# A change to a kernel

A Trainium2 kernel in raw Bass. Each change is traced through the code before it is run; then its result is given, and at the end why.

## The inputs

From the reference program:

~~~python
kernel_name = 'mk_gps_d1_gnn_r8_6ba634'
~~~

The reference program's inputs, by name, type and shape:

~~~text
x: float32 [6250, 256]
src: int32 [200000]
dst: int32 [200000]
L0_gnn_W_l: float32 [256, 256]
L0_gnn_b_l: float32 [256]
L0_gnn_W_r: float32 [256, 256]
L0_gnn_W_ln: float32 [256, 256]
L0_mix_w_qkv: float32 [256, 768]
L0_mix_b_qkv: float32 [768]
L0_mix_kln_g: float32 [32]
L0_mix_kln_b: float32 [32]
L0_mix_vln_g: float32 [32]
L0_mix_vln_b: float32 [32]
L0_mix_w1: float32 [256, 256]
L0_mix_b1: float32 [256]
L0_mix_w2: float32 [256, 256]
L0_mix_b2: float32 [256]
L0_ffn_Wr: float32 [256, 8]
L0_ffn_W1s: float32 [256, 1024]
L0_ffn_b1s: float32 [1024]
L0_ffn_W2s: float32 [1024, 256]
L0_ffn_b2s: float32 [256]
L0_ffn_W1p: float32 [8, 256, 1024]
L0_ffn_b1p: float32 [8, 1024]
L0_ffn_W2p: float32 [8, 1024, 256]
L0_ffn_b2p: float32 [8, 256]
~~~

## The kernel

This version passes the check below. Parts that the changes do not touch are left out, as marked.

~~~python
import concourse.bass as bass
from concourse import mybir
from contextlib import ExitStack
F32 = mybir.dt.float32
I16 = mybir.dt.int16
I32 = mybir.dt.int32
U32 = mybir.dt.uint32
ALU = mybir.AluOpType
ACT = mybir.ActivationFunctionType
AX = mybir.AxisListType.X
RMAX = bass.bass_isa.ReduceOp.max
IND = bass.IndirectOffsetOnAxis
ds = bass.ds
P = 128
NODES, D = 6250, 256
# ... lines 16 to 18 left out
KD = D // P
U = 7
# ... lines 21 to 28 left out
HEADS, HC = 8, 32
NH2 = 2 * HEADS
F = 1024
KF = F // P
E, TOPK = 8, 2
AHEAD = 2
PADROWS = NP + P
# ... lines 36 to 42 stand in the diff
REST = NT * TOPK - 2 * PAIRS
STEPS = (REST * P + E * (P - 1)) // P
STEPS += STEPS % 2
LIST = 32
assert STEPS + AHEAD <= LIST
EPS = 1e-5
XCH = 7
BY_ACT = 4
RW = D + 2
def node_steps(eng, p_r, begin, step, plain):
    touched = eng.alloc_register("touched")
    eng.reg_mov(p_r, 0)
    def both(edges):
        with eng.If_lt(p_r, 1):
            step(0, edges, second=False)
        with eng.Else():
            step(eng.snap(p_r, min_val=1, max_val=NT - 1), edges)
        eng.reg_add(p_r, p_r, 1)
# ... lines 61 to 67 left out
    p = eng.snap(p_r, min_val=0, max_val=NT - 1)
    with eng.Fori(p, NT):
        both(None)
    step(NT, None, first=False)
class Word:
    def __init__(self, eng, row, most, name="word"):
        self.eng, self.row, self.most = eng, row, most
        self.word = eng.alloc_register(name)
    def look_up(self, it):
        self.eng.reg_mov(self.word, self.eng.value_load(self.row[:, ds(NI - it, 1)], min_val=0, max_val=self.most))
    def now(self):
        return self.eng.snap(self.word, min_val=0, max_val=self.most)
class Own:
    def __init__(self, eng, sem, ready):
        self.eng, self.sem, self.ready = eng, sem, ready
        self.done = eng.alloc_register("own_done")
        eng.reg_mov(self.done, 0)
    def mark(self, ins):
        ins.then_inc(self.sem, 1)
        self.eng.reg_add(self.done, self.done, 1)
# ... lines 88 to 90 left out
    def step(self, ins, constant_wait=False):
        ins.then_inc(self.sem, 1)
        self.eng.reg_add(self.done, self.done, 1)
        if constant_wait:
            self.eng.wait_ge(*self.ready)
        self.eng.wait_ge(self.sem, self.done)
def gps_layer(nc, x, idx, dst, wl, bl, wr, wln, wkv, bkv, wq, bq, kvg, kvb, w1, b1, w2, b2, wrt,
              w1s, b1s, w2s, b2s, w1p, b1p, w2p, b2p, ident, triu, valid, iota, tcol, eoff,
              hmask, slot0, out):
    ctx = ExitStack()
    with ctx:
        def sb(name, shape, dt=F32):
            return ctx.enter_context(nc.sbuf_tensor(name, shape, dt))
# ... lines 104 to 108 left out
        slot_d = nc.dram_tensor("slot_d", [SLOTS, RW], F32, kind="Internal").ap()
# ... lines 110 to 114 left out
        iota_s = sb("iota_s", [P, P])
# ... lines 116 to 141 left out
        ring = [region[:, NT * D + b * U * RW:][:, 0:U * RW].rearrange("p (u d) -> p u d", d=RW) for b in range(RING)]
        at = 0
        w1p_s, w2p_s = [], []
        for h in range(2):
            w1p_s.append(region[:, at:at + KD * F].rearrange("p (k f) -> p k f", f=F))
            w2p_s.append(region[:, at + KD * F:at + 2 * KD * F].rearrange("p (j d) -> p j d", d=D))
            at += 2 * KD * F
        hid2_s = region[:, at:at + 2 * F].rearrange("p (j t) -> p j t", t=BOTH)
        at += 2 * F
        b2p_s = region[:, at:at + E * D].rearrange("p (e d) -> p e d", d=D)
        b1p_s = region[:, at + E * D:at + E * (D + KF)].rearrange("p (e j) -> p e j", j=KF)
# ... lines 153 to 159 left out
        idx_s = [sb(f"idx_s{b}", [P, U], I32) for b in range(RING)]
        onehot = sb("onehot", [P, 2, U, P])
        NS = NG + 2
        span_s = sb("span_s", [1, 2 * NS], I32)
        word_s = sb("word_s", [1, 3, NI + 1], I32)
        tile_i = onehot[:, :, :, :].rearrange("p a b c -> p (a b c)")[:, 0:2 * NS].bitcast(I32)
        xg_s, yg_s, gb2_s = ([late[:, (2 * i + h) * RW:][:, 0:RW] for h in range(2)] for i in range(3))
        yg_s, gb2_s = ([a[:, 0:D] for a in b] for b in (yg_s, gb2_s))
        tick_s = [late[0:1, 6 * RW + h * KF:][:, 0:KF] for h in range(4)]
        pad_s = late[:, 7 * RW:8 * RW]
        stok_s = [sb(f"stok_s{h}", [P, 1], I32) for h in range(2)]
        gate_s = [sb(f"gate_s{h}", [P, 1]) for h in range(2)]
        rows2_s = sb("rows2_s", [P, 2, RW])
        xfp_s = sb("xfp_s", [P, TOPK, RW])
        yg2_s = wkv_s[:, 0, :].rearrange("p (h d) -> p h d", d=D)
# ... lines 175 to 181 stand in the diff
        b1_h = [sb(f"b1_h{h}", [P, KF]) for h in range(2)]
        work = sb("work", [P, 4, 2 * D])
        flat = work[:, :, :].rearrange("p a b -> p (a b)")
        dst32_s = flat[:, 0:(NG + 2) * U].bitcast(I32)
        ext_s = flat[:, (NG + 2) * U:][:, 0:2 * NS]
        extr_s = onehot[:, :, :, :].rearrange("p a b c -> p (a b c)")[:, 2 * NS:4 * NS]
# ... lines 188 to 212 left out
        oh_s = sb("oh_s", [P, TOPK, E])
        ohp_s = sb("ohp_s", [P, TOPK, E])
        sel_s = sb("sel_s", [P, E])
        base_s = sb("base_s", [P, E])
        rv_s = sb("rv_s", [P, 16])
        posi_s = sb("posi_s", [P, TOPK], I32)
# ... lines 219 to 222 left out
        tabi_s = late[0:1, tab_at + 4 * LIST:tab_at + 7 * LIST].bitcast(I32).rearrange("p (a b) -> p a b", b=LIST)
        bkv_s = act_s[0:1, :, :].rearrange("p a b -> p (a b)")
        nti_s = sb("nti_s", [1, 2, E], I32)
# ... lines 226 to 232 left out
        p_y = pb("p_y", [P, 2, D])
# ... lines 234 to 240 left out
        h_wide = [up_bank[j // 2 % 3][:, j % 2 * 2:j % 2 * 2 + 2, :].rearrange("p a b -> p (a b)") for j in range(KF)]
        h_one = [p_h[j // HALF][:, j % HALF, :] for j in range(KF)]
        y_bank = (p_y[:, 0, :], p_agg1[:, 0:D])
        WIDE, SEVERAL = 2 ** RING, 4 ** RING
        names = """wts const dstin xin xn nrm xna xnst aggz ext extr span own_dve
# ... lines 246 to 249 left out
            pick taken rows rin rb dt dtc dh dgl dy dyg dw1 dw2
            bp w1p0 w1p1 w2p0 w2p1 pads tok0 tok1 bias0 bias1 xg0 xg1 yt ytc yh ygl yy yg0 yg1 scat""".split()
        S = {n: sem(f"s_{n}") for n in names}
        s_row = [sem(f"s_row{b}") for b in range(RING)]
        block = ctx.enter_context(nc.Block())
        def rows(ap, t, n=P):
            return ap[ds(t * n, n), :]
# ... lines 257 to 260 left out
        loads = [(id_s[:, :], ident), (triu_s[:, :], triu), (valid_s[:, :], valid), (iota_s[:, :], iota),
# ... lines 262 to 272 left out
        def _(sp):
# ... lines 274 to 280 left out
            def load_idx(b, rev):
                sp.dma_start(idx_s[b][:, :], idx[ds(RING * rev + (RING - 1 - b), 1), :, :].squeeze(0)
# ... lines 283 to 291 left out
            sp.dma_start(out[NP:NP + P // 2, :], zero_s[0:P // 2, :]).then_inc(S["ost"], 16)
            sp.wait_ge(S["xnst"], 16 * (NT // XCH))
            sp.wait_ge(S["span"], 2)
            with sp.Fori(0, KI) as it:
                for b in range(RING):
                    next_idx(b, it, it * -1 + (NI - 2))
# ... lines 298 to 305 stand in the diff
            sp.reg_mov(unpaired, FIRST - 1)
            def look_up_pick():
# ... lines 308 to 332 stand in the diff
                    sp.wait_ge(S["x2"], p + 1)
                    sp.dma_start(xr_s[:, :], rows(x, t)).then_inc(S["xr"], 16)
                    sp.dma_start(xnr_s[:, :], rows(xn_d, t)).then_inc(S["xnr"], 16)
                if edges is not None:
                    plain(edges)
                if second and first:
                    if not isinstance(p, int):
                        with sp.If_lt(unpicked, p_r):
                            look_up_pick()
                            load_pair(p)
                if second and first:
                    sp.wait_ge(S["o"], p + 1)
                    sp.dma_start(rows(out, done), o_s[:, :]).then_inc(S["ost"], 16)
            rev_r = sp.alloc_register("next_rows")
            def plain(edges):
                rev = edges[0] * -1 + (NI - 1)
                sp.reg_mov(rev_r, sp.snap(rev - ((rev + 63) >> 6)))
                for b in range(RING):
                    next_idx(b, edges[0], sp.snap(rev_r, min_val=0, max_val=NI - 1))
# ... lines 352 to 356 left out
            p_r = sp.alloc_register("tile")
            node_steps(sp, p_r, lambda it: (it, word.now() >> RING), step, plain)
            flag, turned = sp.alloc_register("flag"), sp.alloc_register("turned")
            def load_weights(h, s):
                e = sp.value_load(tabi_s[0:1, 0, ds(s, 1)], min_val=0, max_val=E - 1)
                return (lambda: sp.dma_start(w1p_s[1 - h], w1p[ds(e, 1), :, :].squeeze(0).rearrange("(k p) f -> p k f", p=P)
                                             ).then_inc(S[f"w1p{h}"], 16),
                        lambda: sp.dma_start(w2p_s[1 - h], w2p[ds(e, 1), :, :].squeeze(0).rearrange("(j p) d -> p j d", p=P)
                                             ).then_inc(S[f"w2p{h}"], 16))
            def load_rows(h, s):
                o = sp.value_load(tabi_s[0:1, 1, ds(s, 1)], min_val=0, max_val=SLOTS - P)
                sp.dma_start(xg_s[h], slot_d[ds(o, P), :]).then_inc(S[f"xg{h}"], 16)
            sp.wait_ge(S["padi"], 1)
            for e in range(E):
                o = sp.value_load(pad_i[0:1, e:e + 1], min_val=0, max_val=SLOTS - P)
# ... lines 372 to 385 stand in the diff
            sp.dma_start(rows(out, 0), o_s[:, :]).then_inc(S["ost"], 16)
            with sp.Fori(0, STEPS // 2) as it:
                for h in range(2):
                    s = 2 * it + h
                    o = sp.value_load(tabi_s[0:1, 1, ds(s + AHEAD, 1)], min_val=0, max_val=SLOTS - P)
                    same = sp.value_load(tabi_s[0:1, 2, ds(s + AHEAD, 1)], min_val=0, max_val=1)
                    sp.reg_mov(turned, sp.snap(s + 1))
                    sp.wait_ge(S[f"tok{h}"], it + 1)
                    sp.wait_ge(S["yt"], turned)
                    sp.dma_start(xg_s[h], slot_d[ds(o, P), :]).then_inc(S[f"xg{h}"], 16)
                    sp.reg_mov(flag, same)
                    with sp.If_lt(flag, 1):
                        first, second = load_weights(h, s + AHEAD)
# ... lines 399 to 402 left out
                    with sp.Else():
                        sp.wait_ge(S["yh"], s * KF + KF)
                        sp.dma_start(tick_s[h], w1p[0, 0:1, 0:KF]).then_inc(S[f"w1p{h}"], 16)
                        sp.wait_ge(S["yy"], s + 1)
                        sp.dma_start(tick_s[2 + h], w1p[0, 0:1, 0:KF]).then_inc(S[f"w2p{h}"], 16)
            for h in range(2):
                sp.wait_ge(S[f"w1p{h}"], 16 * (STEPS // 2 + 1))
                sp.wait_ge(S[f"w2p{h}"], 16 * (STEPS // 2 + 1))
                sp.wait_ge(S[f"xg{h}"], 16 * (STEPS // 2 + 1))
        @block.gpsimd
        def _(pool):
# ... lines 414 to 420 left out
            for i in (2, 3):
                pool.dma_start(out[NP + i * P // 4:NP + (i + 1) * P // 4, :], zero_s[0:P // 4, :]
                               ).then_inc(S["scat"], 16)
                pool.dma_start(slot_d[SLOTS - P + i:SLOTS - P + i + 1, 0:D], zero_s[0:1, :]).then_inc(S["sc"], 16)
# ... lines 425 to 428 left out
            turn = pool.alloc_register("turn")
            turn16 = pool.alloc_register("turn16")
            group = pool.alloc_register("group")
            pool.reg_mov(group, 2)
            pool.reg_mov(turn16, 16)
            def gather_edges(b):
# ... lines 435 to 441 left out
                pool.reg_add(group, group, 1)
            def plain(edges):
                for b in range(RING):
                    gather_edges(b)
                pool.reg_add(turn16, turn16, 16)
# ... lines 447 to 451 left out
            def scatter_slots():
                pool.wait_ge(S["const"], 3)
                pool.wait_ge(S["pay"], turn)
                for k in range(TOPK):
                    pool.indirect_dma_start(out=slot_d, out_offset=IND(ap=posi_s[:, k:k + 1], axis=0),
                                            in_=xfp_s[:, k, :], in_offset=None).then_inc(S["sc"], 16)
            def add_pair(h):
                pool.wait_ge(S["const"], 3)
                pool.wait_ge(S["dyg"], pairs)
                pool.wait_ge(S["scat"], pairs32)
                pool.wait_ge(S["ost"], stored)
                pool.indirect_dma_start(out=out, out_offset=IND(ap=stok2_s[:, h:h + 1], axis=0),
                                        in_=yg2_s[:, h, :], in_offset=None, compute_op=ALU.add).then_inc(S["scat"], 16)
            def step(p, edges, first=True, second=True):
                if edges is not None:
                    word.look_up(edges[0] + 1)
                for b in range(RING):
                    if edges is not None:
                        gather_edges(b)
                    if b == 1 and second:
                        with pool.If_lt(unpaired, turn):
                            pool.reg_add(pairs, pairs, 1)
                            pool.reg_add(stored, stored, 16)
                            add_pair(0)
                    if b == 2 and second:
                        with pool.If_lt(one, turn):
                            scatter_slots()
                        with pool.If_lt(unpaired, turn):
                            add_pair(1)
                            pool.reg_add(pairs32, pairs32, 32)
                if edges is not None:
                    pool.reg_add(turn16, turn16, 16)
                pool.reg_add(turn, turn, 1)
            pool.wait_ge(S["sc"], 32)
            pool.reg_mov(turn, 0)
            one = pool.alloc_register("one")
            pool.reg_mov(one, 1)
            pool.wait_ge(S["span"], 2)
            word = Word(pool, word_s[0:1, 0, :], WIDE * NT - 1)
            word.look_up(KI)
            unpaired, pairs, pairs32, stored = (pool.alloc_register(n) for n in ("unpaired", "pairs", "pairs32", "stored"))
            pool.reg_mov(unpaired, FIRST)
            pool.reg_mov(pairs, 1)
            pool.reg_mov(pairs32, 32)
            pool.reg_mov(stored, 16 * (FIRST - 2))
            p_r = pool.alloc_register("tile")
            node_steps(pool, p_r, lambda it: (it, word.now() >> RING), step, next_edges)
            scatter_slots()
            pool.wait_ge(S["ost"], 16 * NT + 16)
            pool.reg_add(pairs, pairs, 1)
            add_pair(0)
            pool.wait_ge(S["scat"], 32 * PAIRS + 16)
            add_pair(1)
            turn2 = pool.alloc_register("turn2")
            pool.reg_mov(turn2, 2)
            done16 = pool.alloc_register("done16")
            pool.reg_mov(done16, 32 * (PAIRS + 1))
            with pool.Fori(0, STEPS // 2) as it:
                for h in range(2):
                    pool.wait_ge(S["const"], 3)
                    pool.wait_ge(S[f"yg{h}"], turn2)
                    pool.wait_ge(S["scat"], done16)
                    pool.indirect_dma_start(out=out, out_offset=IND(ap=stok_s[h][:, 0:1], axis=0),
                                            in_=yg_s[h][:, :], in_offset=None, compute_op=ALU.add
                                            ).then_inc(S["scat"], 16)
                    pool.reg_add(done16, done16, 16)
                pool.reg_add(turn2, turn2, 1)
            pool.wait_ge(S["scat"], 32 * (PAIRS + 1) + 16 * STEPS)
        @block.scalar
        def _(act):
            with act.Fori(0, NT // XCH) as c:
# ... lines 523 to 525 left out
                for j in range(BY_ACT):
                    xj = x_s[:, ds(c * XCH + j, 1), :].squeeze(1)
                    i = nc.scalar.activation(xj, xj, ACT.Identity, bias=nb_s[:, j:j + 1], scale=rs_s[:, j:j + 1])
# ... lines 529 to 531 left out
                act.dma_start(xn_d[ds(c * (XCH * P), XCH * P), :].rearrange("(t p) d -> p t d", p=P),
                              x_s[:, ds(c * XCH, XCH), :]).then_inc(S["xnst"], 16)
            act.wait_ge(S["const"], 3)
            act.wait_ge(S["wts"], WTS)
            def copy_xt_kv(m):
# ... lines 537 to 539 left out
                nc.scalar.activation(xt_s[:, m % 2 * 2:m % 2 * 2 + 2, :], p_t[:, 0:2, :], ACT.Identity,
                                     bias=ones_s[:, 0:1]).then_inc(S["kvtc"], 1)
            def plus_one(m):
# ... lines 543 to 545 left out
                nc.scalar.activation(kvp_s[m % 2].rearrange("p c s e -> p (c s e)"), kvn_s, ACT.Identity,
                                     scale=valid_s[:, m:m + 1], bias=valid_s[:, m:m + 1]).then_inc(S["kvp"], 1)
            copy_xt_kv(0)
            for m in range(NT):
# ... lines 550 to 558 left out
                nc.scalar.activation(sd_s[:, :], ve_s[:, :], ACT.Sqrt, bias=eps_s[:, 0:1], scale=1.0 / HC
# ... lines 560 to 567 left out
            pairs, unpaired = act.alloc_register("pairs"), act.alloc_register("unpaired")
            act.reg_mov(pairs, 0)
            act.reg_mov(unpaired, FIRST - 1)
            unturned = act.alloc_register("unturned")
            act.reg_mov(unturned, FIRST - 2)
            def pair(at, between):
                act.reg_add(pairs, pairs, 1)
                k = act.snap(pairs, min_val=1, max_val=PAIRS)
                act.wait_ge(S["rb"], k)
                for j in range(KF):
                    if j == at:
# ... lines 579 to 586 stand in the diff
                                     ACT.Copy).then_inc(S["dtc"], 1)
            def step(p, edges, first=True, second=True):
                def copy_xf():
                    act.wait_ge(S["txf"], p)
                    act.wait_ge(S["y"], p)
                    nc.scalar.activation(xft_s[:, :, :], p_t[:, 0:2, :], ACT.Copy).then_inc(S["xfc"], 1)
                def gelus(*js):
                    for j in js if second else ():
                        if j % HALF == 0:
                            act.wait_ge(S["h"], p * KF + j + HALF)
                        nc.scalar.activation(hid_s[:, j, :], h_one[j], ACT.Gelu,
                                             bias=b1s_s[:, j:j + 1]).then_inc(S["gl"], 1)
# ... lines 599 to 601 left out
                def keep_xf():
                    act.wait_ge(S["xf"], p)
                    act.wait_ge(S["sc"], 32 * p)
                    for k in range(TOPK):
                        r = nc.scalar.activation(xfp_s[:, k, 0:D], xf_s[:, :], ACT.Copy)
                    r.then_inc(S["xfp"], 1)
                nc.scalar.activation(warm_s[:, :], zero_s[:, 0:1], ACT.Gelu)
                if second:
                    if not isinstance(p, int):
                        with act.If_lt(unpaired, p_r):
# ... lines 612 to 614 left out
                    elif p >= FIRST:
# ... lines 616 to 624 left out
                if first:
                    act.wait_ge(S["sage"], p + 1)
                    for j in range(KD):
                        r = nc.scalar.activation(act_s[:, j, :], p_a[:, j, :], ACT.Relu, bias=bl_s[:, j:j + 1])
                    r.then_inc(S["relu"], 1)
                if first:
                    act.wait_ge(S["mix1"], p + 1)
                    for j in range(KD):
                        r = nc.scalar.activation(act_s[:, 2 + j, :], p_c[:, 1, j * P:(j + 1) * P], ACT.Gelu,
                                                 bias=c1_s[:, j:j + 1])
# ... lines 635 to 650 left out
            p_r = act.alloc_register("tile")
            node_steps(act, p_r, lambda it: (it, word.now() >> RING), step, lambda edges: word.look_up(edges[0] + 1))
# ... lines 653 to 656 left out
            with act.Fori(0, STEPS // 2) as it:
                for h in range(2):
                    s = 2 * it + h
                    act.wait_ge(S[f"bias{h}"], it + 1)
                    for j in range(KF):
# ... lines 662 to 665 left out
                        nc.scalar.activation(hid_s[:, j, :], h_one[j], ACT.Gelu,
                                             bias=b1_h[h][:, j:j + 1]).then_inc(S["ygl"], 1)
        @block.vector
        def _(dve):
# ... lines 670 to 673 left out
            with dve.Fori(0, NT // XCH) as c:
# ... lines 675 to 681 left out
                V.tensor_scalar(ve_s[:, 0:XCH], mv_s[:, :, 1:2].squeeze(2), EPS, None, ALU.add).then_inc(S["ve"], 1)
                dve.wait_ge(S["sd"], c + 1)
                own.step(V.reciprocal(rs_s[:, 0:XCH], sd_s[:, 0:XCH]))
                V.scalar_tensor_tensor(out=nb_s[:, :], in0=mv_s[:, :, 0:1].squeeze(2), scalar=-1.0, in1=rs_s[:, 0:XCH],
                                       op0=ALU.mult, op1=ALU.mult).then_inc(S["nrm"], 1)
# ... lines 687 to 697 left out
            V.tensor_scalar(ext_s[:, NS:], ext_s[:, NS:], -1.0, None, ALU.mult).then_inc(S["ext"], 1)
# ... lines 699 to 743 left out
            def hot(g, b, t=None):
                out, rows = onehot[:, b % 2, :, :], iota_s[:, :].unsqueeze(1).to_broadcast([P, U, P])
# ... lines 746 to 796 left out
            def prepare_next(g):
                dve.reg_mov(wide, word.word)
                dve.reg_mov(wide, dve.snap(wide, min_val=0, max_val=SEVERAL * NT - 1) & 1)
                with dve.If_eq(wide, 0):
                    hot(g, 1).then_inc(S["oneh"], 1)
            def finish(edges, b):
# ... lines 803 to 812 left out
                with dve.Else():
                    ready()
                    a = agg_s[:, ds(last[b], 1), :].squeeze(1)
                    V.scalar_tensor_tensor(out=a, in0=p_agg[b % 2], scalar=upper_s[:, ds(mixed, 1)], in1=a,
                                           op0=ALU.mult, op1=ALU.add)
                    own.step(V.tensor_scalar(lower_s[:, 0:1], upper_s[:, ds(mixed, 1)], -1.0, 1.0, ALU.mult, ALU.add))
                    t = dve.snap(last[b] - 1).with_bounds(min_val=0, max_val=NT - 1)
                    a = agg_s[:, ds(t, 1), :].squeeze(1)
                    V.scalar_tensor_tensor(out=a, in0=p_agg[b % 2], scalar=lower_s[:, 0:1], in1=a,
                                           op0=ALU.mult, op1=ALU.add).then_inc(S["added"], 1)
            def null_weights():
                dve.wait_ge(S["wk"], 1)
                own.step(V.tensor_copy(sq_s, p_kv[1]))
                own.step(V.tensor_tensor(sq_s, sq_s, p_kv[0], ALU.subtract))
                for k in range(KD):
                    last = V.scalar_tensor_tensor(out=wkv_s[:, k, :], in0=sq_s, scalar=1.0 / D, in1=wkv_s[:, k, :],
                                                  op0=ALU.mult, op1=ALU.add)
                own.step(last)
                w3, mean_w = wkv_s[:, :, :].rearrange("p k (g c) -> p (k g) c", c=HC), kvn_s[:, 0:KD * NH2]
                own.step(V.tensor_reduce(mean_w, w3, AX, ALU.add))
                own.step(V.tensor_scalar(mean_w, mean_w, 1.0 / HC, None, ALU.mult))
                V.tensor_tensor(w3, w3, mean_w.unsqueeze(2).to_broadcast([P, KD * NH2, HC]), ALU.subtract
                                ).then_inc(S["wkc"], 1)
            def squares(m):
                dve.wait_ge(S["sq"], m + 1)
                V.tensor_reduce(ve_s[:, :], sq_s.rearrange("p (g c) -> p g c", c=HC), AX, ALU.add
                                ).then_inc(S["ssq"], 1)
            def scale(m):
# ... lines 841 to 844 left out
                V.tensor_tensor(kvn_s.rearrange("p (g c) -> p g c", c=HC), p_kv[m].rearrange("p (g c) -> p g c", c=HC),
                                rs_s[:, :].unsqueeze(2).to_broadcast([P, NH2, HC]), ALU.mult).then_inc(S["kvn"], 1)
            start = at_group(0, 0)
            hi = dve.value_load(span_s[0:1, start:start + 1], min_val=0, max_val=NT - 1)
            lo = dve.value_load(span_s[0:1, NS + start:NS + start + 1], min_val=0, max_val=NT - 1)
# ... lines 850 to 873 left out
                        squares(m)
                    prepare_rest(edges, b + 1)
            null_weights()
            for it in range(KI):
                kv_iteration(it)
            scale(NT - 1)
# ... lines 880 to 927 stand in the diff
                    i = V.tensor_scalar(yg2_s[:, h, :], yg2_s[:, h, :], gate2_s[:, h:h + 1], None, ALU.mult)
                i.then_inc(S["dyg"], 1)
            gk, bk = kcol_s[:, 0:1], kcol_s[:, 1:2]
            blocks = [hmask_s[:, c, c * P:(c + 1) * P] for c in range(KD)]
            gv, bv = (v[:, HC:].unsqueeze(1).to_broadcast([P, P // HC, HC]) for v in (kvg_s, kvb_s))
            def by_head(a):
                return a.rearrange("p (h e) -> p h e", e=HC)
            dve.wait_ge(S["kvs"], NT + 1)
            for c in range(KD):
                last = V.tensor_tensor(sums_s[:, c, :], p_y[:, c, 0:P], blocks[c], ALU.mult)
            own.step(last)
            dve.sem_inc(S["kvc"], 1)
            own.step(V.tensor_reduce(kcol_s[:, 2:4], sums_s[:, 0:KD, :], AX, ALU.add))
            own.step(V.tensor_scalar(kcol_s[:, 2:4], kcol_s[:, 2:4], 1.0 / HC, -float(NODES), ALU.mult, ALU.add))
            own.step(V.tensor_scalar(kcol_s[:, 4:5], bk, float(NODES), None, ALU.mult))
            for c in range(KD):
                last = V.scalar_tensor_tensor(out=kcol_s[:, 2 + c:3 + c], in0=kcol_s[:, 2 + c:3 + c], scalar=gk,
                                              in1=kcol_s[:, 4:5], op0=ALU.mult, op1=ALU.add)
            own.step(V.tensor_tensor(kcol_s[:, 5:6], bk, gk, ALU.subtract))
            own.step(V.tensor_scalar(kcol_s[:, 5:6], kcol_s[:, 5:6], 1.0 / HC, None, ALU.mult))
            for c in range(KD):
                q = kcol_s[:, 2 + c:3 + c]
                own.step(V.tensor_scalar(part_s[:, c, :], blocks[c], q, None, ALU.mult))
                own.step(V.scalar_tensor_tensor(out=sums_s[:, KD + c, :], in0=sums_s[:, c, :], scalar=gk,
                                                in1=part_s[:, c, :], op0=ALU.mult, op1=ALU.subtract))
            dve.wait_ge(S["kvcs"], 1)
            for c in range(KD):
                inner = sums_s[:, KD + c, :]
                own.step(V.scalar_tensor_tensor(out=inner, in0=p_c[:, 0, c * P:(c + 1) * P], scalar=kcol_s[:, 5:6],
                                                in1=inner, op0=ALU.mult, op1=ALU.add))
                own.step(V.tensor_tensor(by_head(inner), by_head(inner), gv, ALU.mult))
                own.step(V.tensor_tensor(by_head(part_s[:, c, :]), by_head(part_s[:, c, :]), bv, ALU.mult))
                own.step(V.tensor_tensor(inner, inner, part_s[:, c, :], ALU.add))
                last = V.tensor_scalar(kv_s[:, c, :], inner, 1.0 / NODES, None, ALU.mult)
# ... lines 962 to 972 left out
            def mean(p, edges):
                t = at_tile(p)
                dve.wait_ge(S["added"], NG + 1 if edges is None else RING * edges[0] + 1)
                own.step(V.tensor_scalar(c_s[:, 0:1], agg_s[:, ds(t, 1), D:D + 1].squeeze(1), 1.0, None, ALU.max))
                own.step(V.reciprocal(c_s[:, 1:2], c_s[:, 0:1]))
                V.tensor_scalar(mean_s[:, :], agg_s[:, ds(t, 1), 0:D].squeeze(1), c_s[:, 1:2], None, ALU.mult
                                ).then_inc(S["mean"], 1)
            def choose(p):
# ... lines 981 to 983 left out
                own.step(V.max_index(ri_s[:, :], rt_s[:, 2, :], rt_s[:, 1, :]))
                dve.wait_ge(S["ex"], p)
                V.tensor_tensor(rv_s[:, 0:1], rt_s[:, 2, 1:2], rt_s[:, 2, 0:1], ALU.subtract).then_inc(S["mx"], 1)
                own.step(V.tensor_copy(rv_s[:, 6:8], ri_s[:, 0:2]))
                own.step(V.tensor_tensor(oh_s[:, :, :], iota_s[:, 0:E].unsqueeze(1).to_broadcast([P, TOPK, E]),
                                         rv_s[:, 6:8].unsqueeze(2).to_broadcast([P, TOPK, E]), ALU.is_equal))
                V.tensor_tensor(sel_s[:, :], oh_s[:, 0, :], oh_s[:, 1, :], ALU.add).then_inc(S["sel"], 1)
            def position(p):
                dve.wait_ge(S["cnt"], p)
                own.step(V.tensor_tensor(rt_s[:, 3, :], p_c[:, 0, E:2 * E], base_s[:, :], ALU.add))
                V.tensor_tensor(base_s[:, :], p_c[:, 0, 2 * E:3 * E], base_s[:, :], ALU.add).then_inc(S["pos"], 1)
                own.step(V.tensor_tensor(ohp_s[:, :, :], oh_s[:, :, :],
                                         rt_s[:, 3, :].unsqueeze(1).to_broadcast([P, TOPK, E]), ALU.mult))
                own.step(V.tensor_reduce(rv_s[:, 8:10], ohp_s[:, :, :], AX, ALU.add), True)
            def payload(p):
# ... lines 999 to 1003 left out
                V.tensor_scalar(xfp_s[:, :, D:D + 1].squeeze(2).bitcast(I32), tcol_s[:, NT:NT + 1].to_broadcast([P, TOPK]),
                                tcol_s[:, ds(p * -1 + NT, 1)], None, ALU.add)
                V.tensor_copy(xfp_s[:, 0, D + 1:RW], rv_s[:, 5:6])
                V.tensor_tensor(xfp_s[:, 1, D + 1:RW], rv_s[:, 5:6], rv_s[:, 1:2], ALU.mult
# ... lines 1008 to 1035 left out
            def padding():
                own.step(V.memset(pad_s, 0.0))
                own.step(V.tensor_scalar(pad_s[:, D:D + 1].bitcast(I32), tcol_s[:, NT:NT + 1], float(NP), None, ALU.add))
                V.tensor_copy(pad_i[:, :], base_s[0:1, :]).then_inc(S["padi"], 1)
            def tables():
# ... lines 1041 to 1058 left out
                expert, before, row = (tabf_s[:, i, :] for i in range(3))
# ... lines 1060 to 1066 left out
                V.tensor_scalar(tabi_s[:, 1, :], row, float(SLOTS - P), None, ALU.add).then_inc(S["tab"], 1)
# ... lines 1068 to 1070 left out
            def closing_step():
# ... lines 1072 to 1078 left out
                dve.wait_ge(S["dyg"], PAIRS + 1)
# ... lines 1080 to 1161 left out
            def rows_in(h, s, n):
# ... lines 1163 to 1169 left out
                V.tensor_copy(b1_h[h][:, :], b1p_s[:, ds(e, 1), :].squeeze(1)).then_inc(S[f"bias{h}"], 1)
# ... lines 1171 to 1173 left out
            with dve.Fori(0, STEPS // 2) as it:
                for h in range(2):
# ... lines 1176 to 1178 left out
                    dve.wait_ge(S["scat"], 32 * (PAIRS + 1) - 16 + 16 * s)
                    V.tensor_copy(stok_s[h][:, :], xg_s[h][:, D:D + 1].bitcast(I32)).then_inc(S[f"tok{h}"], 1)
                    dve.wait_ge(S["const"], 3)
                    dve.wait_ge(S["yy"], s + 1)
                    V.scalar_tensor_tensor(out=yg_s[h][:, :], in0=y_bank[h], scalar=gate_s[h][:, :], in1=gb2_s[h],
                                           op0=ALU.mult, op1=ALU.add).then_inc(S[f"yg{h}"], 1)
        @block.tensor
        def _(pe):
            mm = nc.tensor.matmul
# ... lines 1188 to 1243 left out
            mm(p_kv[1], ones_s[0:1, :], bkv_s[:, :], start=True, stop=True).then_inc(S["wk"], 1)
# ... lines 1245 to 1269 left out
            for c in range(KD):
                m = mm(p_c[:, 0, c * P:(c + 1) * P], hmask_s[:, c, c * P:(c + 1) * P], sums_s[:, c, :], start=True, stop=True)
            m.then_inc(S["kvcs"], 1)
            pe.wait_ge(S["kvm"], 1)
            for c in range(KD):
                m = mm(p_t[:, 2 * c:2 * c + 2, :].rearrange("p a b -> p (a b)"), kv_s[:, c, :], wq_s[:, c, :],
                       start=True, stop=True)
            m.then_inc(S["at"], 1)
            for c in range(KD):
                m = mm(p_h[1][:, 0, c:c + 1], kv_s[:, c, :], bq_s[:, c:c + 1], start=True, stop=True)
# ... lines 1280 to 1282 left out
            for c in range(KD):
                for k in range(KD):
                    mm(p_h[0][:, 2 * c:2 * c + 2, :].rearrange("p a b -> p (a b)"), at[k][:, c * P:(c + 1) * P], w1_s[:, k, :],
                       start=k == 0, stop=k == KD - 1)
            pe.wait_ge(S["bqc"], 1)
            for c in range(KD):
                for k in range(KD):
                    m = mm(p_h[1][:, 1, c:c + 1], w1_s[:, k, c * P:(c + 1) * P], c_s[:, k:k + 1],
# ... lines 1291 to 1295 left out
            pe.sem_inc(S["dh"], KF)
            pairs, unpaired = pe.alloc_register("pairs"), pe.alloc_register("unpaired")
            pe.reg_mov(pairs, 0)
            pe.reg_mov(unpaired, FIRST - 1)
            unturned = pe.alloc_register("unturned")
            pe.reg_mov(unturned, FIRST - 2)
# ... lines 1302 to 1317 left out
            def logits(p):
                pe.wait_ge(S["xfc"], p)
                pe.wait_ge(S["pos"], p)
                for k in range(KD):
                    m = mm(p_c[:, 0, 0:E], xft_s[:, k, :], wrt_s[:, k, :], start=k == 0, stop=k == KD - 1)
                m.then_inc(S["lg"], 1)
            def sage(p):
                pe.wait_ge(S["tc"], p + 2)
                pe.wait_ge(S["x2"], p + 1)
                for j in range(KD):
                    for k in range(KD):
                        mm(p_a[:, j, :], wl_s[:, k, j * P:(j + 1) * P], xt_s[:, 2 + k, :], start=k == 0, stop=False)
                    for k in range(KD):
                        m = mm(p_a[:, j, :], wr_s[:, k, j * P:(j + 1) * P], xt_s[:, k, :], start=False, stop=k == KD - 1)
                m.then_inc(S["sage"], 1)
            def mix_hidden(p, second):
                if second:
                    pe.wait_ge(S["pos"], p + 1)
                for j in range(KD):
                    for k in range(KD):
                        m = mm(p_c[:, 1, j * P:(j + 1) * P], m1_s[:, k, j * P:(j + 1) * P], xt_s[:, k, :],
                               start=k == 0, stop=k == KD - 1)
                m.then_inc(S["mix1"], 1)
            def gnn(p):
                pe.wait_ge(S["relu"], p + 2)
                for j in range(KD):
                    mm(p_gnn, act_s[:, j, :], wln_s[:, j, :], start=j == 0, stop=j == KD - 1)
            def mix(p):
                pe.wait_ge(S["g1"], p + 2)
                for j in range(KD):
                    m = mm(p_mix, act_s[:, 2 + j, :], w2_s[:, j, :], start=j == 0, stop=j == KD - 1)
                m.then_inc(S["mix2"], 1)
            def shared_up(p, j):
                for k in range(KD):
                    m = mm(h_one[j], w1s_s[:, k, j * P:(j + 1) * P], xft_s[:, k, :],
                           start=k == 0, stop=k == KD - 1)
                m.then_inc(S["h"], 1)
            def shared_down(p, j, y=p_y[:, 0, :]):
                pe.wait_ge(S["gl"], p * KF + j + 1)
                m = mm(y, hid_s[:, j, :], w2s_s[:, j, :], start=j == 0, stop=j == KF - 1)
                if j == KF - 1:
                    m.then_inc(S["y"], 1)
# ... lines 1360 to 1366 stand in the diff
                        m = transpose(p_t[:, 2 * k + h, :], rows2_s[:, h, k * P:(k + 1) * P])
                m.then_inc(S["dt"], 1)
            def pair_up(p, j):
# ... lines 1370 to 1392 stand in the diff
            def step(p, edges, first=True, second=True):
                def sum_group(b):
                    if edges is not None:
                        aggregate(edges, b)
                def count():
                    pe.wait_ge(S["sel"], p)
                    mm(p_c[:, 0, E:2 * E], triu_s[:, :], sel_s[:, :], start=True, stop=True)
                    mm(p_c[:, 0, 2 * E:3 * E], ones_s[:, :], sel_s[:, :], start=True, stop=True
# ... lines 1401 to 1412 left out
                def second_half():
# ... lines 1414 to 1417 left out
                    pe.reg_add(pairs, pairs, 1)
                sum_group(0)
                if second:
                    if not isinstance(p, int):
                        with pe.If_lt(unpaired, p_r):
# ... lines 1423 to 1426 left out
                    elif p >= FIRST:
# ... lines 1428 to 1432 left out
                if second:
                    if not isinstance(p, int):
                        with pe.If_lt(unpaired, p_r):
                            second_half()
                    elif p >= FIRST:
# ... lines 1438 to 1453 left out
                if second:
                    pe.wait_ge(S["o"], p)
                    pe.wait_ge(S["dyg"], pe.snap(pairs, min_val=0, max_val=PAIRS) + 1)
# ... lines 1457 to 1487 left out
            def up(s, h, j):
                for k in range(KD):
                    m = mm(h_one[j], w1p_s[1 - h][:, k, j * P:(j + 1) * P], yxt_s[h][:, k, :],
                           start=k == 0, stop=k == KD - 1)
                m.then_inc(S["yh"], 1)
            def ready(s, h, n):
                pe.wait_ge(S["ytc"], s + 1)
                pe.wait_ge(S[f"w1p{h}"], 16 * n)
# ... lines 1496 to 1499 left out
            with pe.Fori(0, STEPS // 2) as it:
                for h in range(2):
# ... lines 1502 to 1506 left out
                    pe.wait_ge(S[f"w2p{h}"], 16 * it + 16)
# ... lines 1508 to 1575 left out
    out = nc.dram_tensor("out_rows", (PADROWS, D), F32, kind="ExternalOutput").ap()
# ... lines 1577 to 1579 left out
~~~

## The check

Each version is built for the chip and then run in the instruction-level simulator with its race detector on. The run must end, and the outputs must be finite and agree with the reference within bounds. A version can fail by a data race, a semaphore race, a deadlock, NaN or inf, wrong values, a read of memory that it has not written, or a refusal by the build. The simulator fills memory that was never written with NaN and refuses most reads of bytes that still belong to an earlier tile.

## Change 1, to the kernel above

~~~diff
--- before.py
+++ after.py
@@ -36,7 +36,7 @@
 AREA = NP + P
 SLOTS = E * AREA + P
 BOTH = 2 * P
-LAG = -(-(E * (BOTH - 1) + 1) // (TOPK * P))
+LAG = -(-(E * (P - 1) + 1 + P) // (TOPK * P))
 PICK = LAG + 1
 FIRST = PICK + 1
 PAIRS = NT + 1 - FIRST
@@ -175,7 +175,7 @@
         xgt_s = wkv_s[:, 1, :].rearrange("p (k t) -> p k t", t=BOTH)
         stok2_s = sb("stok2_s", [P, 2], I32)
         gate2_s = sb("gate2_s", [P, 2])
-        pick_s = sb("pick_s", [1, 2], I32)
+        pick_s = sb("pick_s", [1, 4], I32)
         pad_i = sb("pad_i", [1, E], I32)
         pickf_s = sb("pickf_s", [1, 7, E])
         picku_s = sb("picku_s", [1, E], U32)
@@ -298,8 +298,9 @@
             sp.wait_ge(S["kvt"], NT)
             sp.dma_start(b1p_s, b1p.rearrange("e p j -> p e j")).then_inc(S["bp"], 16)
             sp.dma_start(b2p_s, b2p.unsqueeze(0).to_broadcast([P, E, D])).then_inc(S["bp"], 16)
-            e_r, o_r, picks = (sp.alloc_register(n) for n in ("expert", "first_row", "picks"))
-            for r in (e_r, o_r, picks):
+            e_r, o_r = ([sp.alloc_register(f"{n}{h}") for h in range(2)] for n in ("expert", "first_row"))
+            picks = sp.alloc_register("picks")
+            for r in (*e_r, *o_r, picks):
                 sp.reg_mov(r, 0)
             unpicked, unpaired = sp.alloc_register("unpicked"), sp.alloc_register("unpaired")
             sp.reg_mov(unpicked, PICK - 1)
@@ -308,25 +309,28 @@
                 sp.reg_add(picks, picks, 1)
                 sp.wait_ge(S["const"], 3)
                 sp.wait_ge(S["pick"], picks)
-                sp.reg_mov(e_r, sp.value_load(pick_s[0:1, 0:1], min_val=0, max_val=E - 1))
-                sp.reg_mov(o_r, sp.value_load(pick_s[0:1, 1:2], min_val=0, max_val=SLOTS - BOTH))
+                for h in range(2):
+                    sp.reg_mov(e_r[h], sp.value_load(pick_s[0:1, 2 * h:2 * h + 1], min_val=0, max_val=E - 1))
+                    sp.reg_mov(o_r[h], sp.value_load(pick_s[0:1, 2 * h + 1:2 * h + 2], min_val=0, max_val=SLOTS - P))
                 sp.sem_inc(S["taken"], 1)
             def load_pair(p):
-                e = sp.snap(e_r, min_val=0, max_val=E - 1)
-                o = sp.snap(o_r, min_val=0, max_val=SLOTS - BOTH)
+                e = [sp.snap(r, min_val=0, max_val=E - 1) for r in e_r]
+                o = [sp.snap(r, min_val=0, max_val=SLOTS - P) for r in o_r]
                 d = sp.snap(picks, min_val=1, max_val=PAIRS)
                 sp.wait_ge(S["const"], 3)
+                sp.wait_ge(S["dh"], d * KF)
+                for h in range(2):
+                    sp.dma_start(w1p_s[h], w1p[ds(e[h], 1), :, :].squeeze(0).rearrange("(k p) f -> p k f", p=P)
+                                 ).then_inc(S["dw1"], 16)
                 sp.wait_ge(S["rin"], d)
                 sp.wait_ge(S["dt"], d)
                 sp.wait_ge(S["sc"], 32 * d + 32 * (PICK - 1))
-                sp.dma_start(rows2_s[:, :, :], slot_d[ds(o, BOTH), :].rearrange("(h p) w -> p h w", p=P)
-                             ).then_inc(S["rows"], 16)
-                sp.wait_ge(S["dh"], d * KF)
-                sp.dma_start(w1p_s[0], w1p[ds(e, 1), :, :].squeeze(0).rearrange("(k p) f -> p k f", p=P)
-                             ).then_inc(S["dw1"], 16)
+                for h in range(2):
+                    sp.dma_start(rows2_s[:, h, :], slot_d[ds(o[h], P), :]).then_inc(S["rows"], 16)
                 sp.wait_ge(S["dy"], d)
-                sp.dma_start(w2p_s[0], w2p[ds(e, 1), :, :].squeeze(0).rearrange("(j p) d -> p j d", p=P)
-                             ).then_inc(S["dw2"], 16)
+                for h in range(2):
+                    sp.dma_start(w2p_s[h], w2p[ds(e[h], 1), :, :].squeeze(0).rearrange("(j p) d -> p j d", p=P)
+                                 ).then_inc(S["dw2"], 16)
             def step(p, edges, first=True, second=True):
                 t, done = at_tile(p), p * -1 + NT
                 if first:
@@ -372,14 +376,15 @@
                 sp.dma_start(slot_d[ds(o, P), :], pad_s).then_inc(S["pads"], 16)
             sp.dma_start(slot_d[SLOTS - P:SLOTS, :], pad_s).then_inc(S["pads"], 16)
             sp.wait_ge(S["tab"], 1)
-            for load in load_weights(0, 0):
-                load()
+            up, down = load_weights(0, 0)
+            sp.wait_ge(S["dh"], KF * (PAIRS + 1))
+            up()
             sp.wait_ge(S["sc"], 32 * (NT + 1))
             sp.wait_ge(S["pads"], 16 * (E + 1))
             for h in range(2):
                 load_rows(h, h)
-            sp.wait_ge(S["dh"], KF * (PAIRS + 1))
             sp.wait_ge(S["dy"], PAIRS + 1)
+            down()
             for load in load_weights(1, 1):
                 load()
             sp.wait_ge(S["o"], NT + 1)
@@ -579,8 +584,10 @@
                         between()
                     if j % 2 == 0:
                         act.wait_ge(S["dh"], k * KF + j + 2)
-                    nc.scalar.activation(hid2_s[:, j, :], h_wide[j], ACT.Gelu,
-                                         bias=b1_h[0][:, j:j + 1]).then_inc(S["dgl"], 1)
+                    for h in range(2):
+                        g = nc.scalar.activation(hid2_s[:, j, h * P:(h + 1) * P], h_wide[j][:, h * P:(h + 1) * P], ACT.Gelu,
+                                                 bias=b1_h[h][:, j:j + 1])
+                    g.then_inc(S["dgl"], 1)
             def copy_pair():
                 act.wait_ge(S["dt"], act.snap(pairs, min_val=0, max_val=PAIRS - 1) + 2)
                 nc.scalar.activation(xgt_s[:, :, :].rearrange("p k t -> p (k t)"), p_t[:, :, :].rearrange("p a b -> p (a b)"),
@@ -880,48 +887,56 @@
             own.step(V.tensor_scalar(base_s[:, :], iota_s[:, 0:E], float(AREA), None, ALU.mult))
             pend, best, onef, cur, rows_f, was = (pickf_s[:, i, :] for i in range(6))
             own.step(V.tensor_copy(cur, base_s[0:1, :]), True)
-            pairs, picks, e_next, e_now = (dve.alloc_register(n) for n in ("pairs", "picks", "expert_next", "expert_now"))
+            pairs, picks = (dve.alloc_register(n) for n in ("pairs", "picks"))
+            e_next, e_now = ([dve.alloc_register(f"expert_{n}{h}") for h in range(2)] for n in ("next", "now"))
             unpicked, unpaired = dve.alloc_register("unpicked"), dve.alloc_register("unpaired")
-            for r, v in ((pairs, 0), (picks, 0), (e_next, 0), (e_now, 0), (unpicked, PICK - 1), (unpaired, FIRST - 1)):
+            for r, v in ((pairs, 0), (picks, 0), (unpicked, PICK - 1), (unpaired, FIRST - 1)):
                 dve.reg_mov(r, v)
+            for r in (*e_next, *e_now):
+                dve.reg_mov(r, 0)
             def pair_in():
                 dve.reg_add(pairs, pairs, 1)
-                dve.reg_mov(e_now, e_next)
+                for h in range(2):
+                    dve.reg_mov(e_now[h], e_next[h])
                 k = dve.snap(pairs, min_val=1, max_val=PAIRS)
                 dve.wait_ge(S["const"], 3)
-                dve.wait_ge(S["rows"], 16 * k)
+                dve.wait_ge(S["rows"], 32 * k)
                 dve.wait_ge(S["scat"], 32 * k)
                 V.tensor_copy(stok2_s[:, :], rows2_s[:, :, D:D + 1].squeeze(2).bitcast(I32))
                 own.step(V.tensor_copy(gate2_s[:, :], rows2_s[:, :, D + 1:RW].squeeze(2)))
                 dve.sem_inc(S["rin"], 1)
             def next_bias():
-                e = dve.snap(e_next, min_val=0, max_val=E - 1)
                 dve.wait_ge(S["const"], 3)
                 dve.wait_ge(S["bp"], 32)
-                V.tensor_copy(b1_h[0][:, :], b1p_s[:, ds(e, 1), :].squeeze(1)).then_inc(S["rb"], 1)
+                for h in range(2):
+                    e = dve.snap(e_next[h], min_val=0, max_val=E - 1)
+                    i = V.tensor_copy(b1_h[h][:, :], b1p_s[:, ds(e, 1), :].squeeze(1))
+                i.then_inc(S["rb"], 1)
             def pick(p):
                 dve.reg_add(picks, picks, 1)
                 k = dve.snap(picks, min_val=1, max_val=PAIRS)
                 dve.wait_ge(S["const"], 3)
                 dve.wait_ge(S["taken"], k)
-                own.step(V.tensor_tensor(pend, base_s[0:1, :], cur, ALU.subtract), True)
-                own.step(V.max(best, pend), True)
-                own.step(V.max_index(picku_s[:, :], best, pend))
-                own.step(V.tensor_copy(was[:, 0:1], picku_s[:, 0:1]))
-                V.tensor_copy(pick_s[:, 0:1], picku_s[:, 0:1])
-                own.step(V.tensor_scalar(onef, iota_s[0:1, 0:E], was[:, 0:1], None, ALU.is_equal))
-                own.step(V.tensor_tensor(rows_f, onef, cur, ALU.mult))
-                own.step(V.tensor_reduce(was[:, 1:2], rows_f, AX, ALU.add))
-                V.scalar_tensor_tensor(out=cur, in0=onef, scalar=float(BOTH), in1=cur, op0=ALU.mult, op1=ALU.add)
-                own.step(V.tensor_copy(pick_s[:, 1:2], was[:, 1:2]))
+                for h in range(2):
+                    own.step(V.tensor_tensor(pend, base_s[0:1, :], cur, ALU.subtract), True)
+                    own.step(V.max(best, pend), True)
+                    own.step(V.max_index(picku_s[:, :], best, pend))
+                    own.step(V.tensor_copy(was[:, 0:1], picku_s[:, 0:1]))
+                    V.tensor_copy(pick_s[:, 2 * h:2 * h + 1], picku_s[:, 0:1])
+                    own.step(V.tensor_scalar(onef, iota_s[0:1, 0:E], was[:, 0:1], None, ALU.is_equal))
+                    own.step(V.tensor_tensor(rows_f, onef, cur, ALU.mult))
+                    V.scalar_tensor_tensor(out=cur, in0=onef, scalar=float(P), in1=cur, op0=ALU.mult, op1=ALU.add)
+                    own.step(V.tensor_reduce(was[:, 1:2], rows_f, AX, ALU.add))
+                    own.step(V.tensor_copy(pick_s[:, 2 * h + 1:2 * h + 2], was[:, 1:2]))
                 dve.sem_inc(S["pick"], 1)
-                dve.reg_mov(e_next, dve.value_load(pick_s[0:1, 0:1], min_val=0, max_val=E - 1))
+                for h in range(2):
+                    dve.reg_mov(e_next[h], dve.value_load(pick_s[0:1, 2 * h:2 * h + 1], min_val=0, max_val=E - 1))
             def pair_out():
                 k = dve.snap(pairs, min_val=1, max_val=PAIRS)
-                e = dve.snap(e_now, min_val=0, max_val=E - 1)
                 dve.wait_ge(S["const"], 3)
                 dve.wait_ge(S["dy"], k + 1)
                 for h in range(2):
+                    e = dve.snap(e_now[h], min_val=0, max_val=E - 1)
                     i = V.tensor_tensor(yg2_s[:, h, :], p_y[:, h, :], b2p_s[:, ds(e, 1), :].squeeze(1), ALU.add)
                 own.step(i)
                 for h in range(2):
@@ -1360,7 +1375,7 @@
             def pair_no():
                 return pe.snap(pairs, min_val=0, max_val=PAIRS - 1)
             def pair_rows(p):
-                pe.wait_ge(S["rows"], 16 * pair_no() + 16)
+                pe.wait_ge(S["rows"], 32 * pair_no() + 32)
                 pe.wait_ge(S["tc"], p + 2)
                 for h in range(2):
                     for k in range(KD):
@@ -1370,23 +1385,24 @@
                 d = pair_no()
                 if j == 0:
                     pe.wait_ge(S["dtc"], d + 1)
-                    pe.wait_ge(S["dw1"], 16 * d + 16)
+                    pe.wait_ge(S["dw1"], 32 * d + 32)
                 if j == 4:
                     pe.wait_ge(S["x2"], p + 1)
                 if j == 6:
                     pe.wait_ge(S["dgl"], d * KF + 2)
-                for c in range(KD):
-                    m = mm(h_wide[j], w1p_s[0][:, c, j * P:(j + 1) * P], xgt_s[:, c, :],
-                           start=c == 0, stop=c == KD - 1)
+                for h in range(2):
+                    for c in range(KD):
+                        m = mm(h_wide[j][:, h * P:(h + 1) * P], w1p_s[h][:, c, j * P:(j + 1) * P],
+                               xgt_s[:, c, h * P:(h + 1) * P], start=c == 0, stop=c == KD - 1)
                 m.then_inc(S["dh"], 1)
             def pair_down(p, j):
                 d = pair_no()
                 if j == 0:
-                    pe.wait_ge(S["dw2"], 16 * d + 16)
+                    pe.wait_ge(S["dw2"], 32 * d + 32)
                     pe.wait_ge(S["o"], p)
                 pe.wait_ge(S["dgl"], d * KF + (j + 1))
                 for h in range(2):
-                    m = mm(p_y[:, h, :], hid2_s[:, j, h * P:(h + 1) * P], w2p_s[0][:, j, :],
+                    m = mm(p_y[:, h, :], hid2_s[:, j, h * P:(h + 1) * P], w2p_s[h][:, j, :],
                            start=j == 0 and h == 0, stop=j == KF - 1, skip_group_check=True)
                 if j == KF - 1:
                     m.then_inc(S["dy"], 1)
~~~

### Trace

1. The hunks, in order:
- `LAG`: `PICK`, `FIRST`, `PAIRS`, `REST` and `STEPS` follow from it.
- `pick_s` grows from 2 to 4 words.
- SP: two `e_r` and two `o_r`. `load_pair` now has two DMAs each on `dw1`, `rows` and `dw2`, and fills `w1p_s[0..1]` and `w2p_s[0..1]`. The `dh` wait moves to the front.
- SP tail: `up()` comes after the `dh` wait, `down()` after the `dy` wait.
- ScalarE: each GELU into `hid2_s` is split in two, with `b1_h[0]` and `b1_h[1]`.
- VectorE: two expert registers each, `rows` at `32 * k`, two biases, two picks of P rows, and `b2p_s` by half.
- TensorE: waits at 32 per pair, `pair_up` split into halves, `pair_down` with `w2p_s[h]`.

2. Constants. NT = 49, since 49 * 128 = 6272 covers 6250. Old LAG = ceil(2041/256) = 8; new LAG = ceil(1145/256) = 5. PICK = 6, FIRST = 7, PAIRS = 43, REST = 98 - 86 = 12. STEPS = (1536 + 1016) // 128 = 19, made even: 20. 20 + 2 <= 32 holds.

3. Can a pick find no full tile? The pending count before pick 1 is 5 * 256 = 1280. Each later tile adds 256 and each pick removes 256. The second half sees 1152, and 8 * 127 + 1 = 1017 already forces one expert to hold 128 rows. Even 44 rows fewer for invalid nodes leaves enough. Full tiles are found every time.

4. Are the slots written when loaded? `sc` starts at 32 and gains 32 per tile. The wait `32 * d + 32 * (PICK - 1)` at d = 1 is 192, which is 5 scattered tiles. For d = 43 it is 1536, or 47 tiles, which equals LAG + 42. This closes.

5. Region space. KD * F = 2048 words. `w1p_s[0]` takes 0-2047, `w2p_s[0]` 2048-4095, `w1p_s[1]` 4096-6143 and `w2p_s[1]` 6144-8191. `hid2_s` starts at 8192, `b2p_s` at 10240 and `b1p_s` at 12288, ending at 12352, below the ring at 12544. The new buffers overlap none of these. SP has passed `kvt` at NT and `xnst` before any load. Other views in the omitted lines are not visible.

6. Weight reuse. Loading pair d waits `dh >= d * KF`: 8 for d = 1, met by `pe.sem_inc(S["dh"], KF)`, and 16 for d = 2, after all of pair 1's ups. TensorE waits `dw1` for 32, 64, ..., 1376, so both DMAs must be complete. The `dw2` DMAs follow `dy >= d` and are read at the same totals. The next pair's increments cannot fill a wait early, because its loads follow `dh` or `dy`.

7. Does moving the `dh` wait before the row load make a cycle? Ups of pair d-1 need rows and weights of pair d-1 only. `pair_rows` for d uses `pair_no()` after `pe.reg_add(pairs, pairs, 1)` in `second_half`. The printed dependency runs forward, so no cycle appears.

8. Tail. `load_weights(0, 0)` targets index 1, which is now live in the pair phase. `up()` follows `dh >= 8 * 44` and `down()` follows `dy >= 44`. Loads into index 0 follow both. This closes.

9. `pick`. In half 0, `cur` is updated, then `own.step` waits on the later reduce and then on the copy. VectorE is strict FIFO, and the wait on a later instruction lies between the write and half 1's read of `cur`. `rows_f` is finished before `cur` changes. `pick_s` words 0-3 are written before `pick` is raised, and `taken` rises only after SP has read all four. This closes.

10. Biases. `rb` is attached to the second of two VectorE copies, and ScalarE waits for it. The last pair's GELUs are ordered before `pair_out` through `dgl` and `dy`; the exact call place of `next_bias` is left out, but both buffers share it.

11. PSUM in `pair_up`. Half 0 runs start and stop, then half 1 starts in the same bank. The Trainium skill's PSUM page says the start clears bits and not data, so the completed half 0 survives. ScalarE waits `k * KF + j + 2`, so both chunks of a bank are done. At j = 6, `dgl >= d * KF + 2` frees bank 0; the increment follows the second activation. In `pair_down` the single start remains and the columns are disjoint. This closes.

12. What did one expert per pair guarantee elsewhere? The results leave by `add_pair(0)` and `add_pair(1)`, accumulating DMAs into `out` at token rows `stok2_s[:, h]`. One expert holds a token once, so the old halves named disjoint rows. The new halves may come from two experts, and TOPK = 2 puts each token with two experts. Can one token be in both halves?

13. Example at pick 1: 640 nodes spread over 8 experts give about 160 pending each. Half 0 takes 128 from the largest and leaves it about 32. Half 1 then takes another expert's first 128, from roughly the same 512 nodes. About one in seven of the first expert's tokens has the second as its other choice, some 18 rows. Over 43 pairs shared rows are all but certain.

14. Does a wait separate the halves? For pair 1, `turn` = 8: `pairs` = 2, `stored` = 96 (initial zeros plus 5 tiles, correct), `pairs32` = 32. `add_pair(0)` waits `scat >= 32`. `add_pair(1)` also waits `scat >= 32`, since `pool.reg_add(pairs32, pairs32, 32)` comes after it. Its `dyg` and `ost` values are unchanged too. For pair 20 both wait at 640. Only the closing pair has `pool.wait_ge(S["scat"], 32 * PAIRS + 16)` between its halves, and the step loop raises `done16` per DMA.

15. Does the queue order them? The Trainium skill's DMA page says two DMAs on one queue are not ordered and that an accumulate reads its destination and writes later, so another accumulate's write in between is lost. The printed `scatter_slots` waits on `const` and `pay`, neither shown to follow the first half's completion. The body of `gather_edges` and the producer of `pay` are partly left out; nothing printed supplies the missing order.

16. Would a checker have flagged the old loop on whole-tensor grounds? The old pair halves were equally unordered and passed, with disjoint rows. That fits a detector using actual rows, and now these overlap. A detector that excuses accumulates on one queue would miss it.

17. Forecast: the picks, loads, banks and counts hold. The fault expected first is two unordered read-modify-writes of the same `out` rows in an early pair. Lost additions would be the second symptom. The remaining doubt is whether the simulator treats same-queue accumulates as ordered.

Verdict before the run: it fails with a data race (chance of passing: 33 in 100).

### Result

The version failed with a data race.

~~~text
RaceCondition: Single-core race (core 0)
READ(out_rows) without proper synchronization with prior op WRITE(out_rows) that updates s_scat to 48, but this READ only waited on s_scat >= 32. Both are SDMA packets (numbered per (queue, engine) ring, over the whole run, in the order their producers registered them): prior is packet #450 on SWDGE queue 0 (qPoolDynamic) engine 0; current is packet #460 on SWDGE queue 0 (qPoolDynamic) engine 0: same ring (engine 0), but no packet from #450 up to (not including) #460 carries DMB, and a bit on the later packet itself orders nothing before it. Remedy: DMB on the earlier packet (or one between th [cut]
Prior Instruction I-1415 :  PL DMACopy out=[dt.float32@out_rows_set:[[256, 6400], [1, 256]]] in=[dt.float32@wkv_s_set:[[1024, 128], [1, 256]], dt.int32@stok2_s_set:[[2, 128], [1, 1]], R[Pool_last_index_1413]] queue=qPoolDynamic mode=Copy oob_is_err=True cce_op=AluOpType.add single_packet=False ant_dge_precooked=False  update:S[s_scat]+=16
Current Instruction I-1463 :  PL DMACopy out=[dt.float32@out_rows_set:[[256, 6400], [1, 256]]] in=[dt.float32@wkv_s_set+256:[[1024, 128], [1, 256]], dt.int32@stok2_s_set+1:[[2, 128], [1, 1]], R[Pool_last_index_1461]] queue=qPoolDynamic mode=Copy oob_is_err=True cce_op=AluOpType.add single_packet=False ant_dge_precooked=False  update:S[s_scat]+=16
~~~

## Trying a fix

Step 14 found this: the prior write from `stok2_s` column 0 raises `s_scat` from 32 to 48, while the current read for column 1 waited only for 32. The second half needs `pairs32` plus 16. The closing pair already has its wait between halves.

~~~diff
--- before.py
+++ after.py
@@ -479,4 +479,5 @@
                             pool.reg_add(stored, stored, 16)
                             add_pair(0)
+                            pool.reg_add(pairs32, pairs32, 16)
                     if b == 2 and second:
                         with pool.If_lt(one, turn):
@@ -484,5 +485,5 @@
                         with pool.If_lt(unpaired, turn):
                             add_pair(1)
-                            pool.reg_add(pairs32, pairs32, 32)
+                            pool.reg_add(pairs32, pairs32, 16)
                 if edges is not None:
                     pool.reg_add(turn16, turn16, 16)
~~~

For pair 1 the halves now wait for 32 and 48, and pair 2 starts at 64. The totals stay 32 per pair, so the closing waits and `done16` still fit. The first half's completion depends on nothing behind the new wait, so no deadlock should arise. The remaining risk is a fault that this race hid, in the weight buffers, the tail loads or a left-out line. Chance of passing: 84 in 100.

The patched version passed the check.

The run confirms that, in the simulator, 16 added to `pairs32` after each half orders the second accumulate behind the first; the patched version was not run on a chip. The patch cures the fault and keeps the two experts per pair. It gives up the overlap of the two halves, and later Pool work queues behind the new wait. The printed code shows no other place to mend: the closing pair and the step loop already wait per DMA.

## Why change 1 failed

The rule comes from the message and from the Trainium skill's DMA page: the same queue does not order a DMA's read behind an earlier DMA's write, and an accumulate's write that lands between another's read and write is lost. A chip could therefore lose additions (not run). The old kernel had the same waits; one expert per pair kept the rows disjoint.

The trace in hindsight. The forecast was right, and steps 12 to 14 decided it. The result settles the doubt of steps 16 and 17: the simulator does not treat a later accumulate's read as ordered after an earlier one's write on one ring. It also settles step 15, since nothing in the left-out lines supplied the order. The 18 shared rows of step 13 are an estimate. Steps 5, 7 and 10 rested partly on left-out lines; the patched version keeps that code and passed.

To carry over. When a change lets two accumulating scatters draw rows from different sources, check whether their destination rows were disjoint only by the old grouping, and whether a completion wait separates the two DMAs, on the same queue or on different ones.
